# A change to a kernel

A Trainium2 kernel in raw Bass. Each change is traced through the code before it is run; then its result is given, and at the end why.

## The inputs

From the reference program:

~~~python
kernel_name = 'mk_decoder_postln_d4_seqx_r4_2deed3'
~~~

The reference program's inputs, by name, type and shape:

~~~text
x: float32 [4, 1024, 256]
ctx_1024: float32 [4, 77, 256]
fside_BxS2_0: float32 [4, 77]
L0_attn_W_qkv: float32 [768, 256]
L0_attn_b_qkv: float32 [768]
L0_attn_W_proj: float32 [256, 256]
L0_attn_b_proj: float32 [256]
L0_attn_s_act_qkv: float32 []
L0_attn_zp_act_qkv: float32 []
L0_attn_s_w_qkv: float32 [768]
L0_attn_zp_w_qkv: float32 [768]
L0_attn_s_attn: float32 []
L0_attn_zp_attn: float32 []
L0_attn_s_act_proj: float32 []
L0_attn_zp_act_proj: float32 []
L0_attn_s_w_proj: float32 [256]
L0_attn_zp_w_proj: float32 [256]
L0_xattn_Wq: float32 [256, 256]
L0_xattn_Wk: float32 [256, 256]
L0_xattn_Wv: float32 [256, 256]
L0_xattn_Wo: float32 [256, 256]
L0_ffn_wg: float32 [256, 8]
L0_ffn_w_gate: float32 [8, 256, 1024]
L0_ffn_w_down: float32 [8, 1024, 256]
L1_attn_Wq: float32 [256, 256]
L1_attn_bq: float32 [256]
L1_attn_Wk: float32 [256, 256]
L1_attn_bk: float32 [256]
L1_attn_Wv: float32 [256, 256]
L1_attn_bv: float32 [256]
L1_attn_q_scale: float32 [16]
L1_attn_q_bias: float32 [16]
L1_attn_k_scale: float32 [16]
L1_attn_k_bias: float32 [16]
L1_attn_v_scale: float32 [16]
L1_attn_v_bias: float32 [16]
L1_attn_Wo: float32 [256, 256]
L1_attn_bo: float32 [256]
L1_ffn_wqkv: float32 [2, 256, 1536]
L1_ffn_q_scale: float32 [2, 64]
L1_ffn_k_scale: float32 [2, 64]
L1_ffn_wo: float32 [2, 512, 256]
L1_ffn_ln_g: float32 [2, 256]
L1_ffn_ln_b: float32 [2, 256]
L1_ffn_w1: float32 [2, 256, 1364]
L1_ffn_b1: float32 [2, 1364]
L1_ffn_w2: float32 [2, 682, 256]
L1_ffn_b2: float32 [2, 256]
L2_attn_norm_w: float32 [256]
L2_attn_in_proj_w: float32 [1024, 256]
L2_attn_conv_w: float32 [512, 1, 4]
L2_attn_conv_b: float32 [512]
L2_attn_x_proj_w: float32 [96, 512]
L2_attn_dt_proj_w: float32 [512, 64]
L2_attn_dt_proj_b: float32 [512]
L2_attn_A_log: float32 [512, 16]
L2_attn_D: float32 [512]
L2_attn_out_proj_w: float32 [256, 512]
L2_xattn_W: float32 [256, 512]
L2_xattn_b: float32 [256]
L2_ffn_W_fc: float32 [1024, 256]
L2_ffn_W_proj: float32 [256, 1024]
L3_attn_Wq: float32 [256, 256]
L3_attn_bq: float32 [256]
L3_attn_Wk: float32 [256, 64]
L3_attn_bk: float32 [64]
L3_attn_Wv: float32 [256, 64]
L3_attn_bv: float32 [64]
L3_attn_Wc: float32 [64, 64]
L3_attn_We: float32 [64, 64]
L3_attn_Wo: float32 [256, 256]
L3_attn_bo: float32 [256]
L3_attn_gamma: float32 [256]
L3_attn_beta: float32 [256]
L3_xattn_Wq: float32 [256, 256]
L3_xattn_Wkv: float32 [256, 512]
L3_xattn_Wout: float32 [256, 256]
L3_xattn_bout: float32 [256]
L3_ffn_w_queries: float32 [256, 256]
L3_ffn_keys: float32 [4, 128, 2, 32]
L3_ffn_down_embed: float32 [4096, 256]
L3_ffn_up_embed: float32 [4096, 256]
L3_ffn_w_gate: float32 [512, 256]
L3_ffn_w_up: float32 [512, 256]
L3_ffn_w_down: float32 [256, 512]
~~~

## The kernel

This version passes the check below. Parts that the changes do not touch are left out, as marked.

~~~python
from contextlib import ExitStack, contextmanager
import concourse.bass as bass
from concourse import mybir
F32 = mybir.dt.float32
BF16 = mybir.dt.bfloat16
U32 = mybir.dt.uint32
U8 = mybir.dt.uint8
ALU = mybir.AluOpType
ACT = mybir.ActivationFunctionType
AX = mybir.AxisListType
P = 128
BATCH, SEQ, DIM = 4, 1024, 256
TOKENS = BATCH * SEQ
CTX = 77
FC = DIM // P
GROUP = 512
GROUPS = TOKENS // GROUP
HEADS, HEAD = 16, 16
SLOT = 32
PACK = P // SLOT
HGS = HEADS // PACK
PADDED = HEADS * SLOT
TILES = SEQ // P
# ... lines 24 to 26 left out
C_ID, C_MEAN, C_ONES, C_HEADMEAN, C_DEN, C_FART, C_FARN, C_KEEPT, C_BEFORE = (P * n for n in range(9))
# ... lines 28 to 51 left out
    def then(instruction):
        count[0] += 1
        instruction.then_inc(sem, 1)
        eng.wait_ge(sem, count[0])
# ... lines 56 to 66 left out
        self.xt = ctx.enter_context(sbuf(nc, "residual", [P, FC, TOKENS], F32))
        self.const = ctx.enter_context(sbuf(nc, "constants", [P, C_END], F32))
        self.id_bf, self.far_t, self.far_n = (ctx.enter_context(sbuf(nc, n, [P, P], BF16)) for n in ("identity_bf16", "far_t_bf16", "far_n_bf16"))
        self.eps = ctx.enter_context(sbuf(nc, "epsilons", [P, 4], F32))
        self.z = ctx.enter_context(sbuf(nc, "norm_sum", [P, 2, FC, GROUP], F32))
        self.sq = ctx.enter_context(sbuf(nc, "norm_squares", [P, 2, FC, GROUP], F32))
        self.root = ctx.enter_context(sbuf(nc, "norm_root", [P, 2, GROUP // P], F32))
    def keep_semaphore(self, name):
        return self.ctx.enter_context(self.nc.semaphore(name))
    def c(self, start, n=P):
        return self.const[:, start:start + n]
def add_norm(chip, toks, psum, product=None, ready=None, bias=None, affine=None, keeps=1.0, beside=None, zero_mean=False):
    nc, z, sq, root = chip.nc, chip.z, chip.sq, chip.root
# ... lines 80 to 167 left out
def centre_products(chip, weights, biases=()):
# ... lines 169 to 195 left out
def fake_quant(nc, then, tmp, level, src, scalars, out):
    inv, zero, scale = (scalars[:, n:n + 1] for n in range(3))
    then(nc.vector.tensor_scalar(tmp, src, inv, zero, ALU.mult, ALU.add))
    then(nc.vector.tensor_scalar(level, tmp, 0.0, QMAX, ALU.max, ALU.min))
    return nc.vector.tensor_scalar(out, level, zero, scale, ALU.subtract, ALU.mult)
PARTS = 3
PAIRS = [(0, 0), (0, 1), (0, 2), (1, 0), (1, 1), (2, 0)]
STACK = len(PAIRS) * HEAD
HALF_HEADS = P // HEAD
HALVES = SEQ // GROUP
PER_HALF = GROUP // P
# ... lines 207 to 213 left out
def split_attention(chip, mode, params, key_bias=None, norm=None, quant=None):
    nc, io = chip.nc, chip.io
    w, wo, b_qk, v_bias, bo = params
    quantised, normed, causal, cross = (mode == m for m in ("quant", "normed", "causal", "cross"))
    own, context, maxed = not cross, cross or causal, not quantised
# ... lines 219 to 225 left out
    def items(half):
        out = [(None, 0)] if context else []
        if own:
            tiles = PER_HALF * (half + 1) if causal else TILES
            out += [(kt, max(0, kt - PER_HALF * half) * P if causal else 0) for kt in range(tiles)]
        return out
    slots = [(g, half, kt, off) for g in range(HGS) for half in range(HALVES) for kt, off in items(half)]
    last_slot = {(g, half): n for n, (g, half, _, _) in enumerate(slots)}
    diagonal = lambda half, kt: causal and kt is not None and kt >= PER_HALF * half
    def first_pass(g):
        out = []
        for qt in range(TILES):
            if context:
                out.append((qt, None, None))
# ... lines 240 to 249 stand in the diff
        out += [("vproj", m, nx, j) for j in range(HALVES)] if own else []
        if normed:
            out += [("vars", m, nx, t) for t in range(sides)]
            out += [(kind, m, nx) for kind in ("vsquares", "vsum", "roots", "inverse", "wide")]
            for t in range(sides):
                out += [("spread", m, nx, t, j) for j in range(HALVES)] + [("split", m, nx, t)]
            out.append(("vaffine", m, nx))
# ... lines 257 to 262 stand in the diff
        for n, (g, half, kt, off) in enumerate(slots):
            s = n % per_group
            if s == 0:
                ahead = prepare(1, 0) if g == 0 else prepare(0, 1) if has_next and g == HGS // 2 else []
            target, nx = ((g + 1) % HGS, (g + 1) // HGS)
            jobs = first_pass(target) if maxed and (not nx or has_next) else []
            spread = max(1, per_group - 3)
            share = jobs[len(jobs) * s // spread:len(jobs) * (s + 1) // spread] if s < spread else []
            take = lambda: [ahead.pop(0) for _ in range(min(at_once, len(ahead))) if s or cross]
            order += due.pop(n, [])
            order.append(("scores", n, 0))
            while turned:
                order.append(("scaled",) + turned.pop(0))
            cuts = [len(share) // 5, 3 * len(share) // 5]
            order += take() + maxima(target, nx, share[:cuts[0]])
            order.append(("scores", n, 1))
            order += maxima(target, nx, share[cuts[0]:cuts[1]])
            if n:
                order.append(("values", n - 1))
                if last_slot[slots[n - 1][:2]] == n - 1:
                    order.append(("raw",) + slots[n - 1][:2])
                    due.setdefault(n + sums_after, []).append(("sums",) + slots[n - 1][:2])
                    done = slots[n - 1][:2]
                    due.setdefault(n + normal_after - (1 if own else 0), []).append(("den_wide",) + done)
                    due.setdefault(n + normal_after, []).append(("normal",) + done)
                    if not quantised:
                        due[n + normal_after].append(("scaled",) + done)
            order += take() + maxima(target, nx, share[cuts[1]:])
            late = [s_ for s_ in due.get(n + 1, []) if s_[0] == "normal"] if quantised else []
            for s_ in late:
                due[n + 1].remove(s_)
                order.append(s_)
                turned.append(s_[1:])
            if jobs and s == min(spread, per_group - 1):
                order.append(("turn", target, nx))
        for n in sorted(due):
            order += due[n]
            if quantised:
                order += [("scaled",) + s_[1:] for s_ in due[n] if s_[0] == "normal"]
        last = slots[-1][:2]
        return order + [("values", len(slots) - 1)] + [(kind,) + last for kind in ("raw", "sums", "den_wide", "normal", "scaled")]
    first_order = prepare(0, 1) + (maxima(0, 1, first_pass(0)) + [("turn", 0, 1)] if maxed else [])
    with ExitStack() as ctx:
        sb = lambda name, shape, dt=F32: ctx.enter_context(sbuf(nc, name, shape, dt))
# ... lines 307 to 318 stand in the diff
        wide_inverse = sb("wide_inverse", [P, raws, PER_HALF * PACK, SLOT])
        stage = chip.z
        room = chip.sq[:, :, :, :].rearrange("p n c t -> p n (c t)")
        features = sb("features", [P, sides, SEQ])[:, :, :] if normed else room
        squares = wide_root = room
        scratch = [nc.dram_tensor(f"{mode}_parts_{t}", (PARTS, DIM, SEQ), BF16).ap() for t in range(2)]
        if own:
# ... lines 326 to 342 left out
        with step(nc, "set set_by_pool dve_step") as (block, set_, set_by_pool, dve_step):
# ... lines 344 to 355 left out
            def _(dve):
# ... lines 357 to 361 left out
                if quantised:
                    then = in_order(dve, dve_step)
                    zero, zero_bf, row = inverse[:, 0, 0:1], parts[:, 0, 0:1], inverse[:, 0, 1:2]
                    then(nc.vector.tensor_copy(zero, quant[:, 2:3]))
                    then(nc.vector.memset(row, 0.0))
                    for p in range(PARTS):
                        then(nc.vector.tensor_copy(zero_bf, zero))
                        then(nc.vector.tensor_tensor(zero, zero, zero_bf, ALU.subtract))
                        then(nc.vector.scalar_tensor_tensor(out=row, in0=zero_bf, scalar=chip.c(C_PARTROW + p, 1), in1=row,
                                                            op0=ALU.mult, op1=ALU.add))
# ... lines 372 to 378 stand in the diff
            ring = {step_: r for r, step_ in enumerate(s for s in order if s[0] in ring_kinds)}
            turns = place
            prepared = [(s[1], s[2]) for s in order if s[0] == "project" and s[3:] == (0, 0)]
            batch_of = lambda nx: b_next if nx else b
            quick = b is None or cross
            raw_index = lambda step_: HALVES * step_[1] + step_[2]
            heads_of = lambda m: slice(m * HALF_HEADS, (m + 1) * HALF_HEADS)
# ... lines 386 to 397 stand in the diff
                    _, m, nx, t = step_
                    count = sides * k_of(step_) + t
                    if normed:
                        eng.wait_ge(affine_ready, HALVES * (count + 1))
                    else:
                        eng.wait_ge(ring_read, ring[("project", m, nx, t, HALVES - 1)] + 1)
# ... lines 404 to 409 left out
                    ops.tensor_tensor(parts[:, 2, :], own_f, parts[:, 1, :], ALU.subtract).then_inc(parts_ready, 1)
                def stage_free(eng, step_):
                    if k_of(step_):
                        eng.wait_ge(ring_ready, last_read[k_of(step_) - 1] + 1)
                @block.tensor
                def _(pe):
                    def ring_bank(step_):
                        r = ring[step_]
                        if r >= 2:
                            pe.wait_ge(ring_read, r - 1)
                        return r_ps[:, r % 2, :]
                    def stacks_ready(g, nx):
                        m = g * PACK // HALF_HEADS
                        if (m, nx) in prepared:
                            pe.wait_ge(stacked[m], 16 * len(PAIRS) * sides)
                            if context:
                                k = prepared.index((m, nx)) + 1
                                pe.wait_ge(now_ready, (2 if cross else 1) * k)
                                if not cross:
                                    pe.wait_ge(keys_loaded, 16 * len(PAIRS) * k)
                    for step_ in order:
                        kind = step_[0]
# ... lines 432 to 438 stand in the diff
                        elif kind == "vproj":
                            _, m, nx, j = step_
                            out = ring_bank(step_)
                            for i in range(PER_HALF):
                                for c in range(FC):
                                    last = nc.tensor.matmul(out[:, i * P:(i + 1) * P], x(c, j)[:, i * P:(i + 1) * P], w[:, 2, c, m * P:(m + 1) * P],
                                                            start=(c == 0), stop=(c == FC - 1))
                            last.then_inc(ring_ready, 1)
                        elif kind == "vars":
                            _, m, nx, t = step_
                            out = ring_bank(step_)
                            pe.wait_ge(squares_ready, place[("squares", m, nx, t)] + 1)
# ... lines 451 to 506 left out
                        elif kind == "values":
# ... lines 508 to 512 left out
                            if own and n == old_slots:
                                pe.wait_ge(ring_read, ring[("vproj", 1, 0, HALVES - 1)] + 1)
                                if normed:
                                    pe.wait_ge(v_done, place[("vaffine", 1, 0)] + 1)
                            if first and g:
                                pe.wait_ge(raw_ready, HALVES * (g - 1) + half + 1)
                            for i in range(PACK):
                                h = PACK * g + i
                                vals = values_now[:, h, :] if kt is None else v[:, kt, h, :]
                                last = nc.tensor.matmul(o_ps[SLOT * i:SLOT * (i + 1), half, off:GROUP], vals,
                                                        probs[0:k_rows, n % 2, i // 2, i % 2, off:GROUP], start=first, stop=final)
                            last.then_inc(outputs_added, 1)
                        elif kind == "sums":
                            _, g, half = step_
                            out = ring_bank(step_)
                            pe.wait_ge(raw_ready, HALVES * g + half + 1)
                            for t in range(PER_HALF):
# ... lines 530 to 535 stand in the diff
                            pe.wait_ge(wide_ready, HALVES * g + half + 1)
                            for t in range(PER_HALF):
                                spread = wide_inverse[:, half % raws, t * PACK:(t + 1) * PACK, :].rearrange("p h r -> p (h r)")
                                last = nc.tensor.transpose(out[:, t * P:(t + 1) * P], spread, chip.c(C_ID))
                            last.then_inc(ring_ready, 1)
                @block.scalar
                def _(act):
# ... lines 543 to 552 stand in the diff
                            if k_of(step_):
                                before = prepared[k_of(step_) - 1]
                                act.wait_ge(ring_ready, ring[("spread",) + before + (sides - 1, HALVES - 1)] + 1)
                            nc.scalar.activation(squares[:, t, :], features[:, t, :], ACT.Square).then_inc(squares_ready, 1)
                        elif kind == "vsquares":
                            _, m, nx = step_
                            act.wait_ge(ring_read, ring[("vproj", m, nx, HALVES - 1)] + 1)
                            act.wait_ge(ring_ready, ring[("vars", m, nx, 0)] + 1)
                            nc.scalar.activation(squares[:, 0, :].rearrange("p (t h d) -> p t h d", t=TILES, d=HEAD), v[:, :, heads_of(m), 0:HEAD],
                                                 ACT.Square).then_inc(v_squares, 1)
                        elif kind == "roots":
                            _, m, nx = step_
                            act.wait_ge(ring_read, ring[("vars", m, nx, sides - 1)] + 1)
                            act.wait_ge(v_summed, k_of(step_) + 1)
                            nc.scalar.activation(head_root[:, :, :, :], head_root[:, :, :, :], ACT.Sqrt, bias=chip.eps[:, 1:2]).then_inc(roots_ready, 1)
# ... lines 568 to 576 left out
                        elif kind == "scores":
# ... lines 578 to 581 left out
                            if n >= 2:
                                act.wait_ge(outputs_added, n - 1)
                            dst = probs[0:k_rows, n % 2, pair, :, off:GROUP]
                            if quantised:
                                act.wait_ge(scores_read, e + 1)
                                nc.scalar.activation(dst, levels[:, e % 2, :, :], ACT.Exp, bias=quant[:, 4:5], scale=scale).then_inc(probs_ready, 1)
                            else:
                                act.wait_ge(scores_ready, e + 1)
                                nc.scalar.activation(dst, s_ps[0:k_rows, 2 * (e % 2):2 * (e % 2) + 2, off:GROUP], ACT.Exp,
                                                     scale=scale).then_inc(probs_ready, 1)
                        elif kind == "raw":
                            _, g, half = step_
                            act.wait_ge(outputs_added, last_slot[(g, half)] + 1)
                            before = raw_index(step_) - raws
# ... lines 596 to 601 stand in the diff
                            nc.scalar.activation(wide_inverse[:, half % raws, :, :], inverse[:, half % raws, :].rearrange("p (n o) -> p n o", o=1)
                                                 .to_broadcast((P, PER_HALF * PACK, SLOT)), ACT.Copy).then_inc(wide_ready, 1)
                @block.vector
                def _(dve):
                    then = in_order(dve, dve_step)
                    tt, ts, copy = nc.vector.tensor_tensor, nc.vector.tensor_scalar, nc.vector.tensor_copy
                    for step_ in order:
                        kind = step_[0]
                        held = ("normal",) + step_[1:] if kind == "scaled" else step_
                        if held in ring and kind != "normal":
                            r = ring[held]
                            src = r_ps[:, r % 2, :]
# ... lines 614 to 623 stand in the diff
                                dve.wait_ge(parts_ready, sides * k_of(step_))
                            factor = quant[:, 1:2] if quantised and t == 0 else 1.0
                            ts(features[:, t, j * GROUP:(j + 1) * GROUP], src, factor, b_qk[:, t, m:m + 1], ALU.mult, ALU.add).then_inc(ring_read, 1)
                        elif kind == "split" and quick:
                            split(dve, nc.vector, then, step_)
                        elif kind == "vproj":
                            _, m, nx, j = step_
                            if nx and b is not None:
                                dve.wait_ge(outputs_added, old_slots)
                            out = v[:, j * PER_HALF:(j + 1) * PER_HALF, heads_of(m), 0:HEAD]
                            rows_ = src.rearrange("p (t h d) -> p t h d", t=PER_HALF, d=HEAD)
                            if v_bias is None:
                                copy(out, rows_).then_inc(ring_read, 1)
                            else:
                                bias = v_bias[:, m * P:(m + 1) * P].rearrange("p (o h d) -> p o h d", o=1, d=HEAD).to_broadcast((P, PER_HALF, HALF_HEADS, HEAD))
# ... lines 639 to 660 left out
                        elif kind == "max":
# ... lines 662 to 665 left out
                            else:
                                cols = min(GROUP, (qt + 1) * P - j * GROUP) if causal else GROUP
                                at = j + kinds - HALVES
                                nc.vector.reduce_max(row_max[:, i, qt, at:at + 1], src[:, 0:cols], AX.X).then_inc(ring_read, 1)
                        elif kind == "turn":
# ... lines 671 to 680 left out
                            dve.wait_ge(ring_ready, r + 1)
                            if turns[step_]:
                                dve.wait_ge(top_written, 16 * turns[step_])
                            copy(top_rows[:, :], src[0:PARTS * PACK * TILES, 0:P]).then_inc(ring_read, 1)
                        elif kind == "scores" and quantised:
                            _, n, pair = step_
                            e = 2 * n + pair
                            dve.wait_ge(scores_ready, e + 1)
# ... lines 689 to 694 stand in the diff
                        elif kind == "scaled":
                            _, g, half = step_
                            out = ot[:, place[step_] % 2, :]
                            if place[step_] >= 2:
                                dve.wait_ge(heads_joined[place[step_] % 2], 16 * PACK * (place[step_] // 2))
                            tt(out, raw_out[:, half % raws, :], src, ALU.mult).then_inc(ring_read, 1)
                            if quantised:
                                dve.wait_ge(ring_read, r + 1)
                                fake_quant(nc, then, out, byte_room[:, 0:GROUP], out, quant[:, 5:8], out).then_inc(scaled_ready, 1)
                @block.gpsimd
                def _(pool):
                    then = in_order(pool, pool_step)
                    tt, copy = nc.gpsimd.tensor_tensor, nc.gpsimd.tensor_copy
                    for step_ in order:
# ... lines 709 to 720 left out
                        elif kind == "vaffine":
# ... lines 722 to 724 left out
                            wide = lambda n: norm[1][:, n, :].rearrange("p (o u d) -> p o u d", o=1, u=1).to_broadcast((P, TILES, HALF_HEADS, HEAD))
# ... lines 726 to 728 left out
                def _(sp):
                    for step_ in order:
# ... lines 731 to 745 left out
                        elif kind == "turn":
                            g = step_[1]
                            sp.wait_ge(ring_read, ring[step_] + 1)
                            sp.dma_start(top_dram.rearrange("p i (q n) -> (p i q) n", n=P), top_rows[:, :]).then_inc(top_written, 16)
                            sp.wait_ge(top_written, 16 * (turns[step_] + 1))
                            sp.dma_start(q_stack[max_row:rows, PACK * g:PACK * (g + 1), :], top_dram).then_inc(top_loaded, 16)
                        elif kind == "scaled":
                            _, g, half = step_
                            if quantised:
# ... lines 755 to 760 stand in the diff
                                             ot[SLOT * i:SLOT * i + HEAD, place[step_] % 2, :]).then_inc(heads_joined[place[step_] % 2], 16)
                    for m, nx in prepared:
                        sp.wait_ge(stacked[m], 16 * len(PAIRS) * sides)
                    if context and not cross:
                        sp.wait_ge(keys_loaded, 16 * len(PAIRS) * len(prepared))
                    joins = sum(1 for s in order if s[0] == "scaled")
                    for now_joined in heads_joined if joins else ():
                        sp.wait_ge(now_joined, 16 * PACK * joins // 2)
# ... lines 769 to 786 stand in the diff
    width = BATCH * CTX
    with banks(nc, "context_psum", [P, 2 + BATCH, GROUP], F32) as ps, step(
            nc, "projected features_ready parts_ready bias_parts written bias_written stacked values_ready dve_step") as (
            block, projected, features_ready, parts_ready, bias_parts, written, bias_written, stacked, values_ready, dve_step):
        bias_at = 2 * width
# ... lines 792 to 811 left out
        def _(dve):
            then = in_order(dve, dve_step)
            jobs = []
# ... lines 815 to 829 left out
        def _(sp):
            if key_bias is not None:
                sp.wait_ge(bias_parts, 1)
                at = nc.dram_tensor(f"{mode}_bias_parts", (PARTS, width), BF16).ap()
# ... lines 834 to 848 left out
def load_split(chip, ctx, layer, v_bias=True):
    nc, io = chip.nc, chip.io
    sb = lambda name, shape: ctx.enter_context(sbuf(nc, name, shape, F32))
    w = sb("split_w", [P, 3, FC, DIM])
    wo = sb("split_wo", [P, FC, DIM])
    b_qk = sb("split_b", [P, 2, FC])
    bo = sb("split_bo", [P, FC])
# ... lines 856 to 861 left out
def quantised_attention(chip):
    nc, io = chip.nc, chip.io
    with ExitStack() as ctx:
        sb = lambda name, shape: ctx.enter_context(sbuf(nc, name, shape, F32))
        params = load_split(chip, ctx, "L0_attn")
        w, wo, b_qk, _, _ = params
        ten = sb("scalars", [P, 8])
        quant = sb("quant", [P, 11])
        quant_x = quant[:, 8:11]
        with ExitStack() as early:
# ... lines 872 to 880 left out
            with step(nc, "dve_step") as (block, dve_step):
                @block.vector
                def _(dve):
# ... lines 884 to 898 left out
                    jobs = [(w[:, t, c, :], inv[:, t, :], sw[:, 1, t, :], sw[:, 0, t, :]) for t in range(3) for c in range(FC)]
# ... lines 900 to 917 left out
def normed_attention(chip):
    nc, io = chip.nc, chip.io
    with ExitStack() as ctx:
        sb = lambda name, shape: ctx.enter_context(sbuf(nc, name, shape, F32))
        params = load_split(chip, ctx, "L1_attn")
        w, _, b_qk, v_bias, _ = params
# ... lines 924 to 927 left out
        with banks(nc, "bias_means", [P, 2 * FC], F32) as mean_ps, step(nc, "means_ready dve_step") as (block, means_ready, dve_step):
# ... lines 929 to 933 left out
            def _(dve):
                then = in_order(dve, dve_step)
                heads = [w[:, :, :, :].rearrange("p t c (h d) -> p (t c h) d", d=HEAD), v_bias[:, :].rearrange("p (h d) -> p h d", d=HEAD)]
                at = 0
# ... lines 938 to 954 left out
KV_HEADS = 4
REPEAT = HEADS // KV_HEADS
def linear_attention(chip):
    nc, io = chip.nc, chip.io
    with ExitStack() as ctx:
        sb = lambda name, shape: ctx.enter_context(sbuf(nc, name, shape, F32))
# ... lines 961 to 963 left out
        wo, bo = sb("linear_wo", [P, REPEAT, DIM]), sb("linear_bo", [P, FC])
# ... lines 965 to 986 left out
def linear_features(chip, b, wq, bq, wkv, bkv, wc, wk, wkv_up, q_f, k_f, k_rows, v_rows):
    nc = chip.nc
    part = lambda j: slice(j * GROUP, (j + 1) * GROUP)
# ... lines 990 to 993 left out
    jobs = queries[:4] + keys + rows + queries[4:]
# ... lines 995 to 1068 left out
def linear_chunks(chip, q_f, k_f, k_rows, v_rows, ot):
    nc = chip.nc
    with ExitStack() as ctx:
        sb = lambda name, shape: ctx.enter_context(sbuf(nc, name, shape, F32))
        masked = sb("masked_products", [P, 2, KV_HEADS, GROUP])
        state = sb("linear_state", [P, 2, P])
        raw = sb("linear_raw", [P, 2, GROUP])
        inverse, wide = sb("linear_inverse", [P, 2, KV_HEADS * REPEAT]), sb("linear_inverse_wide", [P, 2, KV_HEADS * REPEAT, SLOT])
# ... lines 1077 to 1081 left out
        own = lambda g: slice(SLOT * g, SLOT * g + HEAD)
        with step(nc, "products_ready masked_ready state_summed state_ready out_ready raw_ready sums_ready inverse_ready wide_ready spread_ready out_done dve_step") as (
# ... lines 1084 to 1086 left out
            def _(pe):
# ... lines 1088 to 1110 left out
                def sums(c):
# ... lines 1112 to 1118 left out
                def spread(c):
# ... lines 1120 to 1183 left out
def context_mlp(chip):
    nc, io = chip.nc, chip.io
    with ExitStack() as ctx:
        rows = ctx.enter_context(sbuf(nc, "context_rows", [CTX, BATCH, DIM], F32))
        stage = ctx.enter_context(sbuf(nc, "context_stage", [P, FC, CTX], F32))
# ... lines 1189 to 1216 left out
def concat_context(chip):
    nc, io = chip.nc, chip.io
    with ExitStack() as ctx:
        sb = lambda name, shape: ctx.enter_context(sbuf(nc, name, shape, F32))
        w = sb("concat_w", [P, 2 * FC, DIM])
        bias = sb("concat_b", [P, FC])
        sums = sb("context_sums", [P, FC, BATCH])
# ... lines 1224 to 1251 left out
def spiking_ffn(chip):
# ... lines 1253 to 1255 left out
    steps, beta, threshold = 5, 0.9, 1.0
    with ExitStack() as ctx:
        sb = lambda name, shape: ctx.enter_context(sbuf(nc, name, shape, F32))
        w1, w2 = sb("fc_w", [P, FC, inner]), sb("proj_w", [P, ic, DIM])
        h = sb("hidden", [P, ic, GROUP])
        y, mem, spike, total = (sb(n, [P, FC, GROUP]) for n in ("drive", "membrane", "spike", "spikes"))
# ... lines 1262 to 1312 left out
EXPERTS, EXPERT_INNER = 8, 1024
CAPACITY = 2 * TOKENS // EXPERTS
TOKEN_TILES = TOKENS // P
ROUND_EXPERTS = 4
def token_rows(chip, rows, logits=None, gate_w=None):
    nc = chip.nc
    per = GROUP // P
    with ExitStack() as ctx:
        stage = ctx.enter_context(sbuf(nc, "token_stage", [P, FC, GROUP], F32))
# ... lines 1322 to 1347 left out
def route(chip, logits, place, scatter_to, gates):
    nc = chip.nc
    E, N = EXPERTS, TOKEN_TILES
    with ExitStack() as ctx:
        sb = lambda name, shape: ctx.enter_context(sbuf(nc, name, shape, F32))
# ... lines 1353 to 1357 left out
        total = sb("tile_totals", [P, 2, 2, N, E])
        slot = sb("slots", [P, 2, N])
# ... lines 1360 to 1363 left out
        wide = lambda t: t.rearrange("p (n o) -> p n o", o=1).to_broadcast((P, N, E))
# ... lines 1365 to 1433 left out
    slots = EXPERTS * CAPACITY
# ... lines 1435 to 1438 left out
        sb = lambda name, shape, dt=F32: ctx.enter_context(sbuf(nc, name, shape, dt))
        place, scatter_to = sb("place", [P, 2, TOKEN_TILES], U32), sb("scatter_to", [P, 2, TOKEN_TILES], U32)
# ... lines 1441 to 1565 left out
    sb = lambda name, shape, dt=F32: ctx.enter_context(sbuf(nc, name, shape, dt))
    gathered = [chip.keep_semaphore(f"gathered_{t}") for t in range(tiles)]
    got = sb("got", [P, tiles, 2, DIM])
    at = sb("place_now", [P, tiles, 2], U32)
# ... lines 1570 to 1608 left out
WIDE_HEADS, WIDE = 8, 64
INNER = WIDE_HEADS * WIDE
# ... lines 1611 to 1616 left out
        sb = lambda name, shape: ctx.enter_context(sbuf(nc, name, shape, F32))
# ... lines 1618 to 1656 left out
    H2, HP, half, late = 2 * WIDE_HEADS, WIDE_HEADS // 2, WIDE // 2, 3
    oc = INNER // P
    with ExitStack() as ctx:
        sb = lambda name, shape, dt=F32: ctx.enter_context(sbuf(nc, name, shape, dt))
        wqkv = sb("wide_w", [P, FC, 3 * INNER])
        wo = sb("wide_wo", [P, oc, DIM])
# ... lines 1663 to 1668 left out
        root = sb("qk_root", [P, 2, H2])
        qk, qk_cos = (sb(n, [P, 2, H2, WIDE]) for n in ("qk", "qk_cos"))
        squares, qk_sin = (t[:, :, :, :].rearrange("p n c t -> p n (c t)").rearrange("p n (h d) -> p n h d", d=WIDE) for t in (chip.z, chip.sq))
        qk_t = sb("qk_t", [P, 4, 2, HP, P])
        values = sb("wide_values", [P, 4, INNER])
# ... lines 1674 to 1982 left out
        sb = lambda name, shape: ctx.enter_context(sbuf(nc, name, shape, F32))
# ... lines 1984 to 1989 left out
        h, sq, root = chip.z, chip.sq, chip.root
        gate = sb("gate", [P, 2, GROUP])
        hidden = sb("gated_hidden", [P, 2, HC, GROUP])
        after = sb("gated_after", [P, FC, TOKENS])
# ... lines 1994 to 2089 left out
STATES, TAPS, RANK = 16, 4, 64
SC = 2 * DIM // P
# ... lines 2092 to 2096 left out
        sb = lambda name, shape: ctx.enter_context(sbuf(nc, name, shape, F32))
# ... lines 2098 to 2199 left out
        sb = lambda name, shape: ctx.enter_context(sbuf(nc, name, shape, F32))
# ... lines 2201 to 2328 left out
        sb = lambda name, shape: ctx.enter_context(sbuf(nc, name, shape, F32))
        decay, state, term = (sb(n, [P, 2, SEQ]) for n in ("decay", "state", "term"))
        scaled = sb("added_rows", [P, 2, TILES, P])
# ... lines 2332 to 2334 left out
        total = STATES * SC
        half = lambda j: slice(j * GROUP, (j + 1) * GROUP)
# ... lines 2337 to 2415 left out
KEYS, TOP, SIDES, RHEADS, RDIM = 128, 8, 2, 4, 32
# ... lines 2417 to 2422 left out
        sb = lambda name, shape, dt=F32: ctx.enter_context(sbuf(nc, name, shape, dt))
# ... lines 2424 to 2433 left out
        b["stage"], b["q_t"] = sb("r_stage", [P, FC, GROUP]), sb("r_queries", [P, SIDES, GROUP])
# ... lines 2435 to 2437 left out
        b["sums"] = sb("r_sums", [P, RHEADS, TOP, TOP])
# ... lines 2439 to 2475 left out
    order = [("gate", 0, 0), ("hide", 0, 0)]
# ... lines 2477 to 2489 left out
    order = [s for s in order if (ahead if s[0] in ahead_kinds else current)]
# ... lines 2491 to 2525 left out
                            last = nc.tensor.transpose(rows_ps[:, t // 2, at:at + P], b["stage"][:, c, t * P:(t + 1) * P], chip.c(C_ID))
# ... lines 2527 to 2691 left out
    half = np.arange(0, WIDE, 2, dtype=f)
# ... lines 2693 to 2695 left out
    base = ((half + f(0.4 * WIDE)) / f(1.4 * WIDE)).astype(f)
# ... lines 2697 to 2747 left out
        chip = Chip(nc, ctx, io)
        chip.ctx_t = ctx.enter_context(sbuf(nc, "context", [P, FC, BATCH * CTX], F32))
# ... lines 2750 to 2816 left out
    half = DIM // 4
# ... lines 2818 to 2856 left out
~~~

## The check

Each version is built for the chip and then run in the instruction-level simulator with its race detector on. The run must end, and the outputs must be finite and agree with the reference within bounds. A version can fail by a data race, a semaphore race, a deadlock, NaN or inf, wrong values, a read of memory that it has not written, or a refusal by the build. The simulator fills memory that was never written with NaN and refuses most reads of bytes that still belong to an earlier tile. The race detector takes semaphore waits and drains, with what follows from them, as order. Queue order serves between TensorE's matmuls and transposes, except in the row-tile case below; on another engine it does not order a compute instruction's write after an earlier compute instruction's read, whatever the distance. It also counts as data races, when nothing orders them, two engines on one PSUM bank and 32-partition quadrant, reads included; two matmuls from different row tiles of one tiling mode into one bank and quadrant; and two Pool instructions in which different Q7 cores both read or both write the same 16 partitions, the cores being counted from each operand's start partition. A wait on an engine's compute instruction covers its earlier compute instructions. Most reads of SBUF or PSUM bytes last written under another tensor's name are refused, padding included.

## Change 1, to the kernel above

~~~diff
--- before.py
+++ after.py
@@ -240,10 +240,11 @@
             if own:
                 out += [(qt, i, j) for i in range(PACK) for j in range(1 + qt // PER_HALF if causal else HALVES)]
         return out
-    ring_kinds = ("project", "vproj", "vars", "spread", "max", "turn", "sums", "normal")
+    ring_kinds = ("project", "vproj", "vars", "spread", "max", "turn", "sums", "normal", "out", "out_mean", "out_var", "out_spread")
+    stage_pieces = 1 if cross else HALVES * FC
     per_group = len(slots) // HGS
     def prepare(m, nx):
-        out = [("stage", m, nx)] + ([("contexts", m, nx)] if context else [])
+        out = [("stage", m, nx, piece) for piece in range(stage_pieces)] + ([("contexts", m, nx)] if context else [])
         for t in range(sides):
             out += [("project", m, nx, t, j) for j in range(HALVES)]
             out += [("squares", m, nx, t)] if normed else [("split", m, nx, t)]
@@ -257,6 +258,74 @@
         return out
     def maxima(g, nx, jobs):
         return [("max", g, nx) + job for job in jobs]
+    def staggered(at, m, nx):
+        where = [(at + piece, ("stage", m, nx, piece)) for piece in range(stage_pieces)]
+        if context:
+            where.append((at, ("contexts", m, nx)))
+        if not normed:
+            steps = [("project", m, nx, 0, 0), ("project", m, nx, 0, 1), ("split", m, nx, 0), ("project", m, nx, 1, 0), ("project", m, nx, 1, 1),
+                     ("split", m, nx, 1), ("vproj", m, nx, 0), ("vproj", m, nx, 1)]
+            return where + list(zip((at + k for k in (2, 4, 5, 6, 8, 9, 11, 13)), steps))
+        steps = [("project", m, nx, 0, 0), ("project", m, nx, 0, 1), ("project", m, nx, 1, 0), ("squares", m, nx, 0), ("project", m, nx, 1, 1),
+                 ("vproj", m, nx, 0), ("squares", m, nx, 1), ("vars", m, nx, 0), ("vproj", m, nx, 1), ("vars", m, nx, 1), ("vsquares", m, nx),
+                 ("vsum", m, nx), ("roots", m, nx), ("inverse", m, nx), ("wide", m, nx), ("spread", m, nx, 0, 0), ("spread", m, nx, 0, 1),
+                 ("split", m, nx, 0), ("spread", m, nx, 1, 0), ("spread", m, nx, 1, 1), ("split", m, nx, 1), ("vaffine", m, nx)]
+        return where + list(zip((at + k for k in (2, 3, 5, 5, 6, 8, 8, 9, 11, 12, 12, 14, 16, 18, 20, 22, 23, 24, 25, 26, 27, 27)), steps))
+    def finishing():
+        where = [(1, ("out", 0, 0)), (2, ("out", 0, 1)), (4, ("out", 1, 0)), (5, ("out", 1, 1))]
+        later = 0
+        if quantised:
+            where += [(4, ("out_mean", 0)), (7, ("out_mean", 1))]
+            later = 2
+        return where + [(4 + later, ("out_squares", 0)), (7 + later, ("out_squares", 1)), (7 + later, ("out_var", 0)), (9 + later, ("out_var", 1)),
+                        (11 + later, ("out_root",)), (13 + later, ("out_inverse",)), (15 + later, ("out_spread", 0)), (16 + later, ("out_spread", 1))]
+    dve_cost = {"project": 0.75, "vproj": 0.7, "vars": 0.25, "vsum": 1.2, "inverse": 2.7, "spread": 1.45, "sums": 0.2, "scaled": 0.7,
+                "out": 0.75, "out_mean": 1.4, "out_var": 0.2, "out_inverse": 0.2, "out_spread": 1.4}
+    def own_order(has_next, finish):
+        places = 3 * per_group
+        plan = {}
+        def put(n, place, step_):
+            plan.setdefault(3 * n + place, []).append(step_)
+        if finish:
+            for place, step_ in finishing():
+                put(0, place, step_)
+        for place, step_ in staggered(6 if finish else 3, 1, 0) + (staggered(3 * (HGS // 2 * per_group) + 3, 0, 1) if has_next else []):
+            put(0, place, step_)
+        for (g, half), n in last_slot.items():
+            put(n + 1, 2, ("raw", g, half))
+            put(n + 2, 2, ("sums", g, half))
+            put(n + 3, 1, ("den_wide", g, half))
+            put(n + 3 if quantised else n + 4, 2 if quantised else 1, ("normal", g, half))
+            put(n + 4, 0 if quantised else 1, ("scaled", g, half))
+        for g in range(HGS):
+            target, nx = (g + 1) % HGS, (g + 1) // HGS
+            jobs = first_pass(target) if maxed and (not nx or has_next) else []
+            if not jobs:
+                continue
+            cost = lambda job: 0.2 + (PACK * CTX if job[1] is None else min(GROUP, (job[0] + 1) * P - job[2] * GROUP) if causal else GROUP) / 960
+            last = places - 9
+            base = places * g
+            other = [sum(dve_cost.get(step_[0], 0) for step_ in plan.get(base + q, [])) for q in range(last)]
+            total, done = sum(other) + sum(cost(job) for job in jobs), 0.0
+            for q in range(last):
+                done += other[q]
+                while jobs and (q == last - 1 or done + cost(jobs[0]) / 2 <= total * (q + 1) / last):
+                    done += cost(jobs[0])
+                    plan.setdefault(base + q, []).append(("max", target, nx) + jobs.pop(0))
+            plan.setdefault(base + last, []).append(("turn", target, nx))
+        if quantised:
+            for steps in plan.values():
+                steps.sort(key=lambda step_: {"scaled": 0, "normal": 2}.get(step_[0], 1))
+        order = []
+        for n in range(len(slots) + 5):
+            live = n < len(slots)
+            order += [("scores", n, 0)] if live else []
+            order += plan.get(3 * n, [])
+            order += [("scores", n, 1)] if live else []
+            order += plan.get(3 * n + 1, [])
+            order += [("values", n - 1)] if 0 < n <= len(slots) else []
+            order += plan.get(3 * n + 2, [])
+        return order
     def main_order(has_next):
         order, due, turned = [], {}, []
         sums_after, normal_after, at_once = (2, 4, 2 if maxed else 1) if own else (1, 2, len(prepare(0, 0)))
@@ -307,12 +376,12 @@
         q_stack = sb("query_stack", [rows, HEADS, SEQ], BF16)
         ot = sb("heads_out", [P, 2, GROUP])
         joined = sb("joined_heads", [P, FC, SEQ])
+        out_sq = sb("out_squares", [P, HALVES, FC, GROUP]) if own else None
         probs = sb("probs", [P, 2, 2, 2, GROUP])
         parts = sb("parts", [P, PARTS, SEQ], BF16)
         if quantised:
             levels = sb("levels", [P, 2, 2, GROUP], U8)
-            byte_room = sb("byte_room", [P, FC * SEQ], U8)
-            byte_stage = byte_room[:, :].rearrange("p (j c t) -> p j c t", j=HALVES, c=FC)
+            byte_room = sb("byte_room", [P, GROUP], U8)
         raws = HALVES if cross else 1
         raw_out = sb("raw_out", [P, raws, GROUP])
         inverse = sb("inverse", [P, raws, PER_HALF * PACK])
@@ -372,7 +441,7 @@
                     then(nc.vector.tensor_scalar(k_stack[STACK:rows, :, :], k_stack[STACK:rows, :, :], row[STACK:rows, :], None, ALU.mult))
         if context:
             context_stacks(chip, mode, params, key_bias, joined, parts, context_parts, keys_c, values_c)
-        def attend(order, b, b_next, s_ps, r_ps, o_ps):
+        def attend(order, b, b_next, b_before, s_ps, r_ps, o_ps):
             place = {}
             for step_ in order:
                 place[step_] = sum(1 for other in place if other[0] == step_[0])
@@ -386,12 +455,15 @@
             old_slots = HGS // 2 * per_group
             with step(nc, "staged now_ready keys_loaded squares_ready v_squares v_summed roots_ready inverse_ready root_wide affine_ready v_scaled v_done "
                           "parts_ready written stacked_0 stacked_1 ring_ready ring_read top_ready top_written top_loaded scores_ready "
-                          "scores_read probs_ready outputs_added raw_ready wide_ready scaled_ready joined_0 joined_1 dve_step pool_step") as (
+                          "scores_read probs_ready outputs_added raw_ready wide_ready scaled_ready joined_0 joined_1 "
+                          "out_squared out_root_ready out_inverse_ready dve_step pool_step") as (
                     block, staged, now_ready, keys_loaded, squares_ready, v_squares, v_summed, roots_ready, inverse_ready, root_wide, affine_ready, v_scaled, v_done,
                     parts_ready, written, stacked_0, stacked_1, ring_ready, ring_read, top_ready, top_written, top_loaded, scores_ready,
-                    scores_read, probs_ready, outputs_added, raw_ready, wide_ready, scaled_ready, joined_0, joined_1, dve_step, pool_step):
+                    scores_read, probs_ready, outputs_added, raw_ready, wide_ready, scaled_ready, joined_0, joined_1,
+                    out_squared, out_root_ready, out_inverse_ready, dve_step, pool_step):
                 stacked, heads_joined = (stacked_0, stacked_1), (joined_0, joined_1)
                 x = lambda c, j: stage[:, j, c, :]
+                x_of = lambda batch_, j, c: chip.xt[:, c, bass.ds(batch_ * SEQ + j * GROUP, GROUP)]
                 k_of = lambda step_: prepared.index((step_[1], step_[2]))
                 last_read = [max(r for s, r in ring.items() if s[0] in ("project", "vproj") and (s[1], s[2]) == which) for which in prepared]
                 def split(eng, ops, then, step_):
@@ -432,7 +504,7 @@
                         if kind == "project":
                             _, m, nx, t, j = step_
                             out = ring_bank(step_)
-                            pe.wait_ge(staged, k_of(step_) + 1)
+                            pe.wait_ge(staged, stage_pieces * k_of(step_) + (1 if cross else FC * (j + 1)))
                             for c in range(FC):
                                 last = nc.tensor.matmul(out, w[:, t, c, m * P:(m + 1) * P], x(c, j), start=(c == 0), stop=(c == FC - 1))
                             last.then_inc(ring_ready, 1)
@@ -530,6 +602,34 @@
                                 last = nc.tensor.matmul(out[:, t * PACK:(t + 1) * PACK], raw_out[:, half % raws, t * P:(t + 1) * P],
                                                         chip.c(C_DEN)[:, 0:P:SLOT], start=True, stop=True)
                             last.then_inc(ring_ready, 1)
+                        elif kind == "out":
+                            _, j, c = step_
+                            out = ring_bank(step_)
+                            for k in range(FC):
+                                last = nc.tensor.matmul(out, wo[:, k, c * P:(c + 1) * P], joined[:, k, j * GROUP:(j + 1) * GROUP], start=(k == 0), stop=(k == FC - 1))
+                            last.then_inc(ring_ready, 1)
+                        elif kind == "out_mean":
+                            j = step_[1]
+                            out = ring_bank(step_)
+                            pe.wait_ge(ring_read, ring[("out", j, FC - 1)] + 1)
+                            for c in range(FC):
+                                last = nc.tensor.matmul(out, chip.c(C_MEAN), x_of(b_before, j, c), start=(c == 0), stop=(c == FC - 1))
+                            last.then_inc(ring_ready, 1)
+                        elif kind == "out_var":
+                            j = step_[1]
+                            out = ring_bank(step_)
+                            pe.wait_ge(out_squared, FC * (j + 1))
+                            for t in range(PER_HALF):
+                                for c in range(FC):
+                                    last = nc.tensor.matmul(out[:, t:t + 1], out_sq[:, j, c, t * P:(t + 1) * P], chip.c(C_MEAN, 1), start=(c == 0), stop=(c == FC - 1))
+                            last.then_inc(ring_ready, 1)
+                        elif kind == "out_spread":
+                            j = step_[1]
+                            out = ring_bank(step_)
+                            pe.wait_ge(out_inverse_ready, 1)
+                            for t in range(PER_HALF):
+                                last = nc.tensor.matmul(out[:, t * P:(t + 1) * P], chip.root[:, j, t:t + 1].to_broadcast((P, P)), chip.c(C_ID), start=True, stop=True)
+                            last.then_inc(ring_ready, 1)
                         elif kind == "normal":
                             _, g, half = step_
                             out = ring_bank(step_)
@@ -543,10 +643,13 @@
                     for step_ in order:
                         kind = step_[0]
                         if kind == "stage" and not quantised:
-                            _, m, nx = step_
+                            _, m, nx, piece = step_
                             stage_free(act, step_)
-                            now = chip.xt[:, :, bass.ds(batch_of(nx) * SEQ, SEQ)].rearrange("p c (j t) -> p j c t", j=HALVES)
-                            nc.scalar.activation(stage[:, :, :, :], now, ACT.Copy).then_inc(staged, 1)
+                            if cross:
+                                now = chip.xt[:, :, bass.ds(batch_of(nx) * SEQ, SEQ)].rearrange("p c (j t) -> p j c t", j=HALVES)
+                                nc.scalar.activation(stage[:, :, :, :], now, ACT.Copy).then_inc(staged, 1)
+                            else:
+                                nc.scalar.activation(x(piece % FC, piece // FC), x_of(batch_of(nx), piece // FC, piece % FC), ACT.Copy).then_inc(staged, 1)
                         elif kind == "squares":
                             _, m, nx, t = step_
                             act.wait_ge(ring_read, ring[("project", m, nx, t, HALVES - 1)] + 1)
@@ -596,6 +699,14 @@
                             if before >= 0:
                                 act.wait_ge(ring_read, ring[("normal", before // HALVES, before % HALVES)] + 1)
                             nc.scalar.activation(raw_out[:, half % raws, :], o_ps[:, half, :], ACT.Copy).then_inc(raw_ready, 1)
+                        elif kind == "out_squares":
+                            j = step_[1]
+                            act.wait_ge(ring_read, ring[("out_mean", j) if quantised else ("out", j, FC - 1)] + 1)
+                            for c in range(FC):
+                                nc.scalar.activation(out_sq[:, j, c, :], x_of(b_before, j, c), ACT.Square).then_inc(out_squared, 1)
+                        elif kind == "out_root":
+                            act.wait_ge(ring_read, ring[("out_var", HALVES - 1)] + 1)
+                            nc.scalar.activation(chip.root[:, :, :], chip.root[:, :, :], ACT.Sqrt, bias=chip.eps[:, 0:1]).then_inc(out_root_ready, 1)
                         elif kind == "den_wide":
                             _, g, half = step_
                             act.wait_ge(ring_read, ring[("sums", g, half)] + 1)
@@ -614,10 +725,10 @@
                             if kind != "turn":
                                 dve.wait_ge(ring_ready, r + 1)
                         if kind == "stage" and quantised:
-                            _, m, nx = step_
+                            _, m, nx, piece = step_
                             stage_free(dve, step_)
-                            now = chip.xt[:, :, bass.ds(batch_of(nx) * SEQ, SEQ)].rearrange("p c (j t) -> p j c t", j=HALVES)
-                            fake_quant(nc, then, stage[:, :, :, :], byte_stage, now, quant[:, 8:11], stage[:, :, :, :]).then_inc(staged, 1)
+                            part = x(piece % FC, piece // FC)
+                            fake_quant(nc, then, part, byte_room[:, 0:GROUP], x_of(batch_of(nx), piece // FC, piece % FC), quant[:, 8:11], part).then_inc(staged, 1)
                         elif kind == "project":
                             _, m, nx, t, j = step_
                             if k_of(step_):
@@ -689,6 +800,31 @@
                             if e >= 2:
                                 dve.wait_ge(probs_ready, e - 1)
                             ts(levels[:, e % 2, :, :], s_ps[:, 2 * (e % 2):2 * (e % 2) + 2, :], 0.0, QMAX, ALU.max, ALU.min).then_inc(scores_read, 1)
+                        elif kind == "out":
+                            _, j, c = step_
+                            part = x_of(b_before, j, c)
+                            nc.vector.scalar_tensor_tensor(out=part, in0=src, scalar=bo[:, c:c + 1], in1=part, op0=ALU.add, op1=ALU.add).then_inc(ring_read, 1)
+                        elif kind == "out_mean":
+                            j = step_[1]
+                            for c in range(FC):
+                                part = x_of(b_before, j, c)
+                                last = tt(part, part, src, ALU.subtract)
+                                if c < FC - 1:
+                                    then(last)
+                            last.then_inc(ring_read, 1)
+                        elif kind == "out_var":
+                            copy(chip.root[:, step_[1], :], src[:, 0:PER_HALF]).then_inc(ring_read, 1)
+                        elif kind == "out_inverse":
+                            dve.wait_ge(out_root_ready, 1)
+                            nc.vector.reciprocal(chip.root[:, :, :], chip.root[:, :, :]).then_inc(out_inverse_ready, 1)
+                        elif kind == "out_spread":
+                            j = step_[1]
+                            for c in range(FC):
+                                part = x_of(b_before, j, c)
+                                last = tt(part, part, src, ALU.mult)
+                                if c < FC - 1:
+                                    then(last)
+                            last.then_inc(ring_read, 1)
                         elif kind == "sums":
                             _, g, half = step_
                             nc.vector.reciprocal(inverse[:, half % raws, :], src[:, 0:PER_HALF * PACK]).then_inc(ring_read, 1)
@@ -755,6 +891,8 @@
                                 sp.wait_ge(scaled_ready, place[step_] + 1)
                             else:
                                 sp.wait_ge(ring_read, ring[("normal", g, half)] + 1)
+                            if b_before is not None and not place[step_]:
+                                sp.wait_ge(ring_ready, ring[("out", HALVES - 1, FC - 1)] + 1)
                             for i in range(PACK):
                                 at = (PACK * g + i) % HALF_HEADS * HEAD
                                 sp.dma_start(joined[at:at + HEAD, PACK * g // HALF_HEADS, half * GROUP:(half + 1) * GROUP],
@@ -769,18 +907,24 @@
                     made = sum(1 for s in order if s[0] == "turn")
                     if made:
                         sp.wait_ge(top_loaded, 16 * made)
-        def batch(order, b, b_next):
+        def batch(order, b, b_next, b_before=None, closes=True):
             with banks(nc, "scores", [P, 4, GROUP], F32) as s_ps, banks(nc, "ring", [P, 2, GROUP], F32) as r_ps, \
                     banks(nc, "outputs", [P, 2, GROUP], F32) as o_ps:
-                attend(order, b, b_next, s_ps, r_ps, o_ps)
-            if b is not None:
+                attend(order, b, b_next, b_before, s_ps, r_ps, o_ps)
+            if b is not None and closes:
                 with banks(nc, "norm_psum", [P, 8, GROUP], F32) as norm_ps:
                     add_norm(chip, [bass.ds(b * SEQ + j * GROUP, GROUP) for j in range(HALVES)], norm_ps,
                              product=(wo, lambda j, k: joined[:, k, j * GROUP:(j + 1) * GROUP]), bias=bo, zero_mean=not quantised)
         batch(first_order, None, 0)
-        with nc.Fori(0, BATCH - 1) as b:
-            batch(main_order(True), b, b + 1)
-        batch(main_order(False), BATCH - 1, None)
+        if cross:
+            with nc.Fori(0, BATCH - 1) as b:
+                batch(main_order(True), b, b + 1)
+            batch(main_order(False), BATCH - 1, None)
+        else:
+            batch(own_order(True, False), 0, 1, closes=False)
+            with nc.Fori(1, BATCH - 1) as b:
+                batch(own_order(True, True), b, b + 1, b - 1, closes=False)
+            batch(own_order(False, True), BATCH - 1, None, BATCH - 2)
 def context_stacks(chip, mode, params, key_bias, f, parts, scratch, keys_c, values_c):
     nc = chip.nc
     w = params[0]
~~~

### Trace

1. Hunks in order.
 - `ring_kinds` gains four out kinds. `stage` becomes four pieces, one for cross.
 - `staggered`, `finishing` and `own_order` build a new order. `main_order` now serves cross only.
 - `out_sq` is added: [P,2,2,512] F32, 8 KiB per partition. `byte_room` shrinks from 2048 to 512 bytes.
 - `attend` takes `b_before`, plus three semaphores and `x_of`.
 - The `project` wait on `staged` counts pieces.
 - PE gains out, out_mean, out_var and out_spread on the ring banks.
 - ACT gains piecewise stage, out_squares and out_root.
 - DVE gains piecewise quantised stage and the out kinds, in place on `chip.xt`, with `chip.root`.
 - SP gains a wait before the first write of `joined`.
 - `batch` gains `closes`, and the batch loop is peeled.

2. Is each batch closed exactly once? Batch 0 runs with finish False and `closes=False`. `Fori(1, 3)` runs b=1 and b=2, finishing 0 and 1. The last call, b=3, finishes 2, then `add_norm` closes 3. Every batch is covered once. Stage reads xt of b or b+1 while the out steps write b-1, so the bytes are disjoint.

3. Stage counting. Piece p fills `x(p % 2, p // 2)`: pieces 0,1 are half 0 and 2,3 are half 1. Project (t, j) of preparation k waits `4*k + 2*(j+1)`: 2 or 4 for k=0, 6 or 8 for k=1. In the normed plan project(0,1) stands at offset 3, the place of piece 3. `where` comes before the zipped steps, so the piece is earlier in the list. Reuse of stage in k=1 waits `last_read[0] + 1` on `ring_ready`. For cross one piece gives `k + 1`, as before.

4. Quantised piece: does the shared `byte_room` race? The third instruction of piece p reads it; the second of piece p+1 writes it. Between them the first of piece p+1 goes through `then`, which waits on its own increment, and that wait covers earlier DVE instructions. `scaled` uses the same three-step form with 512 bytes, matching the new width.

5. Ring order. PE numbers steps by `order`; DVE increments `ring_read` at the matching step, except that normal is read at scaled.
 - Not quantised: normal and scaled are put consecutively under one key, 3(n+4)+1, so nothing separates them.
 - Quantised: normal is sorted last at 3(n+3)+2 and scaled first at 3(n+4); only `("scores", n+4, 0)`, outside the ring, lies between.
 
 Increments therefore match ring numbers. The range `len(slots) + 5` reaches the last scaled at iteration len(slots)+3.

6. Do waits ever point forward in the order (a deadlock)? `raw` of slot n is in iteration n+1 after `values n`. `sums` follow at n+2, `den_wide` at n+3, normal after that. With raws = 1, raw waits the preceding normal's read. In the causal plan halves have 5 and 9 slots, so the preceding scaled, at iteration n_prev+4, is at latest n-1, before n+1. `turn` sits at place `places - 9`, and the loop forces all jobs out by `last - 1`. Maxima for group 2 start at slot 14 in causal, while the m=1 splits stand at places up to 15, about slot 5. `vproj` for nx=1 waits `outputs_added` >= old_slots, whose last value is issued in iteration old_slots; the step lies past place 3*old_slots+3+11. No wait points to a later step.

7. Finishing chain, not quantised: out(0,0) 1, out(0,1) 2, out(1,0) 4, squares 0 at 4, out(1,1) 5, squares 1 and var 0 at 7, var 1 at 9, root 11, inverse 13, spread 15 and 16. Quantised adds means at 4 and 7 and shifts the rest by 2.
 - out_squares waits out(j,1) or out_mean j.
 - out_var waits `FC * (j + 1)`, which is 2 then 4.
 - out_root waits out_var(1).
 - Inverse and spread wait 1 each.
 
 All point backward.

8. In-place hazards on xt. out_mean on PE waits `ring_read` of out(j,1), and DVE subtracts only after `ring_ready` of out_mean, so its own earlier write and PE's reads are ordered. The c=0 subtraction goes through `then`; the c=1 increment covers both. out_spread waits `ring_ready`, behind `out_inverse_ready`, behind `out_root_ready`; that ACT instruction follows both out_squares, so ACT's reads are covered too. `root` goes DVE, ACT, DVE, PE, with a wait at each handover.

9. `joined`: PE reads it in out while SP would overwrite it for the new batch. SP waits `ring_ready` of out(1,1)+1 before the first scaled, and all later SP joins follow that wait in program order. The prior block ends with SP waiting 16*4*8//2 = 256 per join semaphore, which matches four scaled of four DMAs each, so the bytes have landed.

10. Arithmetic. out_var: stationary squares [feature, token] against one mean column gives [token, 1] for each t. The two-matmul groups run one after another in disjoint columns; a later start clears bits of finished groups, not their data, as the Trainium skill's PSUM page states. Spread: a broadcast [P,P] stationary against identity gives root[n] on every partition, at token t*128+n. `zero_mean` matches `not quantised`. `eps[:, 0:1]` cannot be compared with the left-out body of `add_norm`.

11. Operands. DVE `out` has one PSUM tensor; in1 and the scalar are in SBUF. The largest ring output is 512 fp32, one bank. out_mean gives TensorE a moving operand with a register offset in xt, in SBUF, contiguous and aligned. `out_sq` is written by ACT under its own name before PE reads it. `root` is written in both halves by out_var before Sqrt.

12. Space: 8 KiB more per partition in own modes. Large visible items: xt 32, z and sq 16, q_stack 32, joined 8, probs 16, parts 6 KiB. Key, value and context buffers are left out, so no total can be formed. This is the main unknown, above all for causal.

13. Moved preparation for (0,1): it begins at slot old_slots+1, the same slot where the old `take` first ran with s = 1. The old waits on `outputs_added`, `parts_ready` and `ring_ready` index by k and ring number, and adapt to the new order. Some SP waits for the stacks are unseen.

14. Weighing: no printed line shows a fault. The riskiest new access is the overwrite of `joined` against the delayed projection, closed by `sp.wait_ge(ring_ready, ring[("out", HALVES - 1, FC - 1)] + 1)`. Unseen space and epsilon remain as residual risk. The forecast is a pass.

Verdict before the run: it passes the check (chance of passing: 76 in 100).

### Result

The version passed the check.

## Why change 1 passed

A near version failed with a data race:

~~~text
RaceCondition: Single-core race (core 0)
READ(heads_out_348) without proper synchronization with prior op WRITE(heads_out_348) which is DVE instruction #226, but this READ is only synchronized with DVE instructions through #225.
Prior Instruction I-2178 : DVE TensorTensor wait:S[joined_1]>=64 out=[dt.float32@heads_out_348_set+512:[[1024, 128], [1, 512]]] in=[dt.float32@raw_out_355_set:[[512, 128], [1, 512]], dt.float32@ring_566_set+512:[[1024, 128], [1, 512]]] op=AluOpType.mult  update:S[ring_read]++1
[cut]
~~~

From that version to this one (the hunks that bear on the fault; 3 others are left out):

~~~diff
--- before.py
+++ after.py
@@ -314,4 +314,7 @@
                     plan.setdefault(base + q, []).append(("max", target, nx) + jobs.pop(0))
             plan.setdefault(base + last, []).append(("turn", target, nx))
+        if quantised:
+            for steps in plan.values():
+                steps.sort(key=lambda step_: {"scaled": 0, "normal": 2}.get(step_[0], 1))
         order = []
         for n in range(len(slots) + 5):
~~~

The place most easily broken is quantised `("normal", g, half)`: PE numbers it in `ring` at its own step, but DVE increments `ring_read` for it only at `scaled`. If another ring step reaches DVE in between, the count no longer names the right reader. The rule is in the code: `dve.wait_ge(ring_read, r + 1)` holds only if DVE reads follow ring order.

With 16 slots per group, (1, 1) ends at slot 31. `normal` goes to key 3·34+2 = 104 and `scaled` to 3·35 = 105. With `has_next`, `staggered` starts at 3·32+3 = 99 and puts `("project", m, nx, 1, 0)` at 99+6 = 105, earlier in that list. The line `steps.sort(key=lambda step_: {"scaled": 0, "normal": 2}.get(step_[0], 1))` moves `scaled` ahead.

The near version lacks it. There the project's increment already brings `ring_read` to r + 1, so the wait after the multiply does not cover the multiply. The message fits: `joined_1>=64` is the fourth `scaled`, place 3, which is (1, 1), and the read is ordered only through #225, one short of #226. The read is likely the first `tensor_scalar` of `fake_quant`; the message does not print it.

On a chip. No chip run of this version is shown, and a pass in the simulator leaves that open.

The trace in hindsight. The forecast was right. Step 5 decided it: `normal` sorted last and `scaled` first, with only scores between, closes exactly the near version's race, though it did not name the colliding project at key 105. Step 14 ranked the `joined` overwrite as riskiest instead.

Step 6 is false where it says the `vproj` step "lies past place 3*old_slots+3+11": the first stands exactly at +11 in the plain plan, and at +8 in the normed plan. Both still come after iteration old_slots, so its conclusion holds. Step 12's "8 KiB more" is too high for the quantised mode, where the smaller `byte_room` gives back 1.5 KiB. Step 13 is false where it says that the waits on `outputs_added` index by k and ring number: the printed ones count slots, as in `dve.wait_ge(outputs_added, old_slots)`.

Steps 10, 12 and 13 left epsilon, space and the stack waits open on omitted lines; the pass settles them for the check.

To carry over. When a reordered schedule lets a consumer read a shared ring later than the producer numbers the step, compute the plan keys and check that no other ring step lands between, or a counted wait is met by the wrong increment.
